# A change to a kernel

A Trainium2 kernel in raw Bass. Each change is traced through the code before it is run; then its result is given, and at the end why.

## The inputs

From the reference program:

~~~python
kernel_name = 'mk_xattn_ffn_d2_seqx_r4_88db03'
~~~

The reference program's inputs, by name, type and shape:

~~~text
x: float32 [8, 512, 256]
ctx_1024: float32 [8, 512, 256]
mask_BxS2_bf1: bool [8, 512]
L0_xattn_Wq: float32 [256, 256]
L0_xattn_bq: float32 [256]
L0_xattn_Wk: float32 [256, 256]
L0_xattn_bk: float32 [256]
L0_xattn_Wv: float32 [256, 256]
L0_xattn_bv: float32 [256]
L0_xattn_Wo: float32 [256, 256]
L0_xattn_bo: float32 [256]
L0_ffn_gate_w: float32 [16, 256]
L0_ffn_e_bias: float32 [16]
L0_ffn_gate_proj: float32 [16, 128, 256]
L0_ffn_up_proj: float32 [16, 128, 256]
L0_ffn_down_proj: float32 [16, 256, 128]
L0_ffn_shared_gate_w: float32 [128, 256]
L0_ffn_shared_up_w: float32 [128, 256]
L0_ffn_shared_down_w: float32 [256, 128]
L1_xattn_gm: float32 [256]
L1_xattn_bm: float32 [256]
L1_xattn_gl: float32 [256]
L1_xattn_bl: float32 [256]
L1_xattn_Wq: float32 [256, 1024]
L1_xattn_Wk: float32 [256, 1024]
L1_xattn_Wv: float32 [256, 1024]
L1_xattn_Wo: float32 [1024, 256]
L1_ffn_gate_w: float32 [8, 256]
L1_ffn_w_gate: float32 [8, 256, 352]
L1_ffn_w_up: float32 [8, 256, 352]
L1_ffn_w_down: float32 [8, 352, 256]
L1_ffn_sw_gate: float32 [256, 704]
L1_ffn_sw_up: float32 [256, 704]
L1_ffn_sw_down: float32 [704, 256]
~~~

## The kernel

This version passes the check below. Parts that the changes do not touch are left out, as marked.

~~~python
from contextlib import ExitStack
import concourse.bass as bass
from concourse import mybir
P = 128
B, S, D = 8, 512, 256
TPB = S // P
NT = B * TPB
DC = D // P
EPS = 1e-5
H0 = 16
HD0 = D // H0
STRIDE = 16
KPH = S // STRIDE
SCALE0 = HD0 ** -0.5
E0, G0, I0 = 16, 4, 128
PG0 = E0 // G0
TOPG0, TOPK0 = 2, 4
N0 = E0 + 1
H1, HD1 = 16, 64
INNER = H1 * HD1
KEYS = 2 * S
NKT = KEYS // P
SCALE1 = HD1 ** -0.5
NPAIR = H1 // 2
NQUAD = H1 // 4
MASKED = 1.0e30
E1, F1, NS1 = 8, 352, 2
TOPK1 = 2
FCH1 = [(f, min(P, F1 - f)) for f in range(0, F1, P)]
NBLK = (B * S * TOPK1 + E1 * (P - 1)) // P
ROUTE_SCALE = 2.5
F32 = mybir.dt.float32
F32R = mybir.dt.float32r
U8 = mybir.dt.uint8
ALU = mybir.AluOpType
ACT = mybir.ActivationFunctionType
AX = mybir.AxisListType
HI, LO = 0, 1
PASSES = [(LO, HI), (HI, LO), (HI, HI)]
class Counted:
    def __init__(self, sem, base=0):
        self.sem, self.base, self.n = sem, base, 0
    def done(self, instruction, by=1):
        instruction.then_inc(self.sem, by)
        self.n += by
        return self.base + self.n
    def now(self):
        return self.base + self.n
def scope(nc, ctx):
    def sb(name, shape, dt=F32):
        return ctx.enter_context(nc.sbuf_tensor(name, shape, dt))
    def ps(name, shape, dt=F32):
        return ctx.enter_context(nc.psum_tensor(name, shape, dt))
    taken = []
    def sem(name):
        taken.append(nc.alloc_semaphore(name=name))
        return taken[-1]
    def give_back():
        if taken:
            nc.clear_and_free_semaphores(taken)
            nc.all_engine_barrier()
    ctx.callback(give_back)
# ... lines 63 to 69 stand in the diff
    dve.wait_ge(s["stats"], n * TPB + TPB)
    dve.memset(ve[:, :], 0.0).then_inc(s["cleared"], 1)
    for t in range(TPB):
        dve.bn_aggr(mv[:, t, :], st[:, t, :]).then_inc(s["moments"], 1)
    dve.wait_ge(s["moments"], n * TPB + TPB)
    dve.wait_ge(s["cleared"], n + 1)
    dve.tensor_scalar(ve[:, :], mv[:, :, 1], EPS, None, ALU.add).then_inc(s["var"], 1)
    dve.wait_ge(s["sd"], n + 1)
    dve.reciprocal(rs[:, :], ve[:, :]).then_inc(s["rstd"], 1)
    dve.wait_ge(s["rstd"], n + 1)
    for t in range(TPB):
        dve.tensor_scalar(dst(t), src(t), mv[:, t, 0:1], rs[:, t:t + 1], ALU.subtract,
                          ALU.mult).then_inc(s["xhat"], 1)
def ln_scalar(act, s, n, ve):
    act.wait_ge(s["var"], n + 1)
    act.activation(ve[:, :], ve[:, :], ACT.Sqrt).then_inc(s["sd"], 1)
def for_batches(eng, emit):
    for k in range(2):
        emit(k, 0, k)
    with eng.Fori(1, B // 2 - 1) as i:
        for k in range(2):
            emit(2 * i + k, i, k)
    for k in range(2):
        emit(B - 2 + k, B // 2 - 1, k)
def layer0_attention(nc, io, res, ident):
    with ExitStack() as ctx:
        sb, ps, sem = scope(nc, ctx)
        xT = sb("a_xT", [P, DC, B * S])
        cT = sb("a_cT", [P, DC, B * S])
        with ExitStack() as inner:
            sb1, ps1, sem1 = scope(nc, inner)
            cin = sb1("a_cin", [P, 2, TPB, D])
            xh = sb1("a_xh", [P, 2, TPB, D])
            ahead = sb1("a_ahead", [P, 4])
            st = sb1("a_st", [P, TPB, 6])
            mv = sb1("a_mv", [P, TPB, 2])
            ve = sb1("a_ve", [P, TPB])
            rs = sb1("a_rs", [P, TPB])
            px = [ps1(f"a_px{k}", [P, DC, S]) for k in range(2)]
            pc = [ps1(f"a_pc{k}", [P, DC, S]) for k in range(2)]
            x_in = [sem1(f"a_x_in{k}") for k in range(2)]
            c_in = [sem1(f"a_c_in{k}") for k in range(2)]
            ls = ln_sems(sem1, "a")
            x_turned, c_turned, x_out, c_out = (sem1(f"a_{n}") for n in ("x_turned", "c_turned", "x_out", "c_out"))
            with nc.Block() as block:
                @block.sync
                def _(sp):
                    def load(b, k):
                        sp.dma_start(res[:, bass.ds(b * TPB, TPB), :],
                                     io["x"][bass.ds(b, 1)].rearrange("b (t p) d -> p (b t) d", p=P)
                                     ).then_inc(x_in[k], 16)
                    def emit(b, i, k):
                        if not (isinstance(b, int) and b >= B - 2):
                            sp.wait_ge(ls["xhat"], TPB * (b + 1))
                            load(b + 2, k)
                    load(0, 0)
                    load(1, 1)
                    for_batches(sp, emit)
                @block.gpsimd
                def _(pool):
                    with pool.Fori(0, B // 2) as i:
                        for k in range(2):
                            b = 2 * i + k
                            pool.wait_ge(c_out, b + 1)
                            for t in range(TPB):
                                hpt = P // KPH
                                pool.dma_start(cin[:, k, t, :],
                                               io["ctx"][bass.ds(b, 1)].rearrange(
                                                   "b (j h) d -> (b h) j d", h=STRIDE)[t * hpt:(t + 1) * hpt]
                                               ).then_inc(c_in[k], 16)
                @block.vector
                def _(dve):
                    for k in range(2):
                        dve.memset(ahead[:, k:k + 1], 0.0).then_inc(x_out, 1)
                    def normalise(b, i, k):
                        dve.wait_ge(x_in[k], 16 * i + 16)
                        ln_vector(dve, ls, b, lambda t: res[:, bass.ds(b * TPB + t, 1), :].rearrange(
                            "p a d -> p (a d)"), st, mv, ve, rs, lambda t: xh[:, k, t, :])
                    def emit(b, i, k):
                        if not (isinstance(b, int) and b == B - 1):
# ... lines 150 to 155 left out
                def _(act):
                    for k in range(2):
                        act.copy(ahead[:, 2 + k:3 + k], ident[:, 0:1]).then_inc(c_out, 1)
                    def emit(b, i, k):
                        if not (isinstance(b, int) and b == B - 1):
# ... lines 161 to 184 left out
        with ExitStack() as inner:
# ... lines 186 to 206 left out
            (w_in, own_ready, bqs_ready, k_done, k_ready, v_done, v_ready, vk_turned, vk_ready, q_done, q_ready,
             s_done, max_ready, shifted, exp_ready, sum_ready, rcp_ready, probs_ready, p_turned, p_ready, pv_done,
             o_ready, y_done, y_added, biased) = (sem2("a_" + n) for n in (
                 "w_in own_ready bqs_ready k_done k_ready v_done v_ready vk_turned vk_ready q_done q_ready s_done "
                 "max_ready shifted exp_ready sum_ready rcp_ready probs_ready p_turned p_ready pv_done o_ready "
                 "y_done y_added biased").split())
            def known(b, *values):
                return isinstance(b, int) and b in values
            with nc.Block() as block:
                @block.sync
                def _(sp):
                    for n in "qkvo":
                        sp.dma_start(w[n][:, :, :], io[f"w{n}0"]).then_inc(w_in, 16)
                    for n in "qkv":
                        sp.dma_start(bias[n][:, :], io[f"b{n}0"]).then_inc(w_in, 16)
                    sp.dma_start(bo[:, :], io["bo0"].partition_broadcast(P)).then_inc(w_in, 16)
                @block.gpsimd
                def _(pool):
# ... lines 225 to 232 left out
                    pool.wait_ge(w_in, 128)
# ... lines 234 to 238 left out
                def _(pe):
# ... lines 240 to 287 left out
                    pe.wait_ge(w_in, 128)
# ... lines 289 to 332 left out
                def _(dve):
                    dve.wait_ge(w_in, 128)
# ... lines 335 to 396 left out
                def _(act):
                    act.wait_ge(w_in, 128)
# ... lines 399 to 438 left out
def moe_routes(nc, io, res, ident, XH, Wt, tag, E, route, rows=None):
    with ExitStack() as ctx:
# ... lines 441 to 444 left out
        st = sb(f"{tag}_st", [P, TPB, 6])
# ... lines 446 to 456 left out
        with nc.Block() as block:
# ... lines 458 to 462 left out
            def _(dve):
                def emit(b, i, k):
                    if not (isinstance(b, int) and b < 2):
# ... lines 466 to 484 left out
            def _(act):
                for k in range(2):
                    act.copy(ahead[:, 2 + k:3 + k], ident[:, 0:1]).then_inc(x_copied, 1)
                def emit(b, i, k):
                    if not (isinstance(b, int) and b == B - 1):
# ... lines 490 to 502 left out
            def _(pe):
# ... lines 504 to 516 left out
                def emit(b, i, k):
                    if not (isinstance(b, int) and b == B - 1):
# ... lines 519 to 609 left out
def moe_experts(nc, io, res, ident, XH, Wt, tag, NX, F, source=None, skip=0, column=0, beside=Nothing()):
# ... lines 611 to 618 left out
    with ExitStack() as ctx:
# ... lines 620 to 656 left out
        with nc.Block() as block:
            @block.sync
            def _(sp):
                def load(e, first=False):
                    if not first:
# ... lines 662 to 722 left out
            def _(act):
                def split(e, j):
                    act.wait_ge(d_done, e * UPE - UPE + AHEAD if not isinstance(e, int) or e > 1 else AHEAD)
# ... lines 726 to 731 left out
                def emit(e, j, u, last):
# ... lines 733 to 741 left out
                    if u == 1 and not (isinstance(e, int) and e == NX - 1):
# ... lines 743 to 745 left out
            def _(pool):
# ... lines 747 to 754 left out
                def emit(e, j, u, last):
# ... lines 756 to 761 left out
                    if u == 1 and not (isinstance(e, int) and e == NX - 1):
# ... lines 763 to 974 left out
def layer1_blocks(nc, io, ident, bexp, xslots, yslots):
    with ExitStack() as ctx:
# ... lines 977 to 992 left out
        w_in = [sem(f"b_w_in{e}") for e in range(E1)]
# ... lines 994 to 1005 left out
        def within(j, lo, hi):
            return not isinstance(j, int) or lo <= j <= hi
        with nc.Block() as block:
# ... lines 1009 to 1025 left out
            def _(pool):
                for e in range(E1):
                    pool.wait_ge(w_in[e], 48)
# ... lines 1029 to 1074 left out
            def _(act):
                for e in range(E1):
                    act.dma_start(wgu[:, e, :, :], io["r1_gu"][:, e]).then_inc(w_in[e], 16)
                    act.dma_start(wd[:, e, 0:2, :], io["r1_d"][e, 0:2 * P].rearrange("(f p) d -> p f d", p=P)
                                  ).then_inc(w_in[e], 16)
                    act.dma_start(wd[0:F1 - 2 * P, e, 2, :], io["r1_d"][e, 2 * P:F1]).then_inc(w_in[e], 16)
# ... lines 1081 to 1135 left out
def layer1_keys_in(nc, io, res, ident, kv, wsp, mb):
    with ExitStack() as ctx:
# ... lines 1138 to 1140 left out
        st = sb("c_st", [P, 2, TPB, 6])
# ... lines 1142 to 1152 left out
        (gb_in, w_in, m_in, m_ready, stats, moments, var, sd, rstd, xhat, turned, y_done, y_hi, y_lo, wq_hi,
         wq_lo, wq_out, m_out) = (sem("c_" + n) for n in (
             "gb_in w_in m_in m_ready stats moments var sd rstd xhat turned y_done y_hi y_lo wq_hi wq_lo wq_out "
# ... lines 1156 to 1158 left out
        with nc.Block() as block:
            @block.sync
            def _(sp):
# ... lines 1162 to 1169 left out
                def emit(b, i, k):
                    if not (isinstance(b, int) and b >= B - 2):
# ... lines 1172 to 1181 left out
            def _(pool):
# ... lines 1183 to 1190 left out
                pool.wait_ge(w_in, 48)
                for q in range(NQUAD):
# ... lines 1193 to 1201 left out
                    pool.dma_start(wsp[q].rearrange("p a w c n -> p (a w c n)"),
# ... lines 1203 to 1206 left out
            def _(act):
                for m, n in enumerate("kvq"):
                    act.dma_start(wr[:, m, :, :], io[f"w{n}1"]).then_inc(w_in, 16)
# ... lines 1210 to 1212 left out
                def emit(b, i, k):
                    if isinstance(b, int) and b == 0:
                        root(0)
                        act.wait_ge(gb_in, 16)
                    if not (isinstance(b, int) and b == B - 1):
                        root(b + 1)
                    if not (isinstance(i, int) and i == 0):
# ... lines 1220 to 1229 left out
            def _(dve):
                def normalise(b, i, k):
# ... lines 1232 to 1250 left out
                    if not (isinstance(b, int) and b < 2):
# ... lines 1252 to 1256 left out
                def emit(b, i, k):
                    if isinstance(b, int) and b == 0:
                        normalise(0, 0, 0)
                    if not (isinstance(b, int) and b == B - 1):
# ... lines 1261 to 1267 left out
            def _(pe):
                def emit(b, i, k):
                    pe.wait_ge(xhat, 2 * TPB * (b + 1))
                    if not (isinstance(i, int) and i == 0):
# ... lines 1272 to 1289 left out
def misc_uses(g0, parity):
    last = isinstance(g0, int) and g0 >= NSTEP - 1
# ... lines 1292 to 1294 left out
def use_before(st):
    if isinstance(st.g, int):
# ... lines 1297 to 1303 left out
def uses_of(st):
    if isinstance(st.g, int):
        if st.g == -1:
            return PROLOGUE
        if st.g in (0, NSTEP - 1, NSTEP):
            return misc_uses(st.g, st.parity)
    return misc_uses(None, st.parity)
def use(st, name):
    return use_before(st) + uses_of(st).index(name) + 1
def order(st):
    if isinstance(st.g, int) and st.g == -1:
        return [(u, 0) for u in PROLOGUE] + [("c", c) for c in (2, 0, 1)] + [("S", c) for c in range(4 * TPB)] + [("N", 0)]
    uses = uses_of(st)
    epilogue = isinstance(st.g, int) and st.g == NSTEP
    out = []
    for u in WHOLE[st.parity]:
        if u in SHARED:
            if u in uses:
                out.append((u, 0))
        elif u[:2] in ("ST", "PV"):
            if not epilogue:
                out.append((u[:2], int(u[2:])))
        elif u[0] == "r":
            if "den" in uses:
                out.append(("r", int(u[1:])))
        elif u[0] in "cSN":
            if "K0" in uses:
                out.append((u[0], int(u[1:] or 0)))
        elif not epilogue:
            out.append((u, 0))
    return out
def for_steps(eng, emit, unroll_halves=False):
    emit(Step(-1, 1, None))
    emit(Step(0, 0, 0, 0, 0, 0))
    def four(b, h):
        for off in range(1, 5):
            emit(Step(8 * b + 4 * h + off, off % 2, 4 * b + 2 * h + off // 2, b, h, off))
    with eng.Fori(0, B - 1) as b:
        if unroll_halves:
            four(b, 0)
            four(b, 1)
        else:
            with eng.Fori(0, 2) as h:
                four(b, h)
    four(B - 1, 0)
    for off in range(1, 4):
        emit(Step(NSTEP - 4 + off, off % 2, NSTEP // 2 - 2 + off // 2, B - 1, 1, off))
    emit(Step(NSTEP, 0, NSTEP // 2, B - 1, 1, 4))
def layer1_pairs(nc, io, res, ident, kv_d, wsp, mb):
    with ExitStack() as ctx:
        sb, ps, sem = scope(nc, ctx)
        kv = sb("d_kv", [P, 2, DC, KEYS], F32R)
        W = [sb(f"d_W{k}", [P, 2, 3, DC, 256], F32R) for k in range(2)]
        K1, K2 = ([[sb(f"d_{n}{j}{h}", [P, KEYS], F32R) for h in range(2)] for j in range(2)] for n in ("K1", "K2"))
        Q0, Q1, Q2 = ([[sb(f"d_{n}{j}{h}", [P, S], F32R) for h in range(2)] for j in range(2)]
                      for n in ("Q0", "Q1", "Q2"))
        V = [sb(f"d_V{k}", [P, NKT, 256]) for k in range(2)]
        pr = sb("d_pr", [P, 4, 2, S])
        acc = sb("d_acc", [P, 2, 2, S])
        osb = sb("d_osb", [P, 2, S])
        rb = sb("d_rb", [P, S])
        OT = sb("d_OT", [P, 2, S])
        Wo = sb("d_Wo", [P, NPAIR, D])
        nm2 = sb("d_nm2", [P, 2, 8, 2])
        nm = sb("d_nm", [P, 2, 8])
        ones = sb("d_ones", [P, HD1])
        onerow = sb("d_onerow", [1, KEYS], F32R)
        ahead = sb("d_ahead", [P, 8])
        pT = [ps(f"d_pT{k}", [P, 2, S]) for k in range(2)]
        pS = ps("d_pS", [P, 2, S])
        pO = ps("d_pO", [P, S])
        pm = ps("d_pm", [P, S])
        (set_up, set_rows, wo_in, kv_in, misc_done, misc_read, k_hi, q_hi, s_done, max_done, m_done, m_copied,
         st_done, exp_done, pv_done, acc_done, o_copied, ot_done, r_done) = (sem("d_" + n) for n in (
             "set_up set_rows wo_in kv_in misc_done misc_read k_hi q_hi s_done max_done m_done m_copied st_done "
             "exp_done pv_done acc_done o_copied ot_done r_done").split())
        w_in = [sem(f"d_w_in{k}") for k in range(2)]
        mask_in = [sem(f"d_mask_in{k}") for k in range(2)]
        copied = sem("d_copied")
        own = (slice(0, HD1), slice(HD1, P))
        other = (slice(HD1, P), slice(0, HD1))
# ... lines 1385 to 1391 stand in the diff
            return (st.parity + 1) % 2, st.g + 1, st.by2 + (1 if st.parity else 0)
        with nc.Block() as block:
# ... lines 1394 to 1409 stand in the diff
                    for what, _ in order(st):
                        if what == "Q":
                            if first or st.off == 0:
                                bb = 0
                            elif st.batch_half == 1 and st.off == 3:
                                bb = st.b + 1
                            elif st.batch_half == 1 and st.off == 4:
                                bb = st.b + 1
                            else:
                                bb = st.b
                            sp.wait_ge(q_hi, 2 * gp + 1)
                            for h in range(2):
                                sp.dma_start(K2[j][h][row0[h] + 1:row0[h] + 2, :].bitcast(F32),
                                             mb[bass.ds(bb, 1), :]).then_inc(mask_in[j], 16)
                        if what == "K1":
                            if not first and not st.parity and st.off:
                                k = 1 if st.off == 2 else 0
                                nq = (2 * st.batch_half + (3 if st.off == 2 else 4)) % NQUAD
                                sp.wait_ge(misc_done, use(st, what))
                                if not (isinstance(st.g, int) and st.g >= NSTEP - 4):
                                    sp.dma_start(W[k][:, :, :, :, :].bitcast(F32), wsp[nq]).then_inc(w_in[k], 16)
                                if st.batch_half == 1 and st.off == 2 and not isinstance(st.b, int):
                                    sp.dma_start(kv[:, :, :, :].bitcast(F32), kv_d[bass.ds(st.b + 1, 1)].rearrange(
                                        "b p a c n -> (b p) a c n")).then_inc(kv_in, 16)
                            if not first and st.off == 0:
                                sp.wait_ge(misc_done, use(st, what))
                                sp.dma_start(W[0][:, :, :, :, :].bitcast(F32), wsp[2]).then_inc(w_in[0], 16)
# ... lines 1437 to 1450 stand in the diff
                        n = use(st, name)
                        if not (isinstance(n, int) and n == 1):
                            pe.wait_ge(misc_read, n - 1)
                    if first or st.off == 0:
                        wk = 0
                    else:
                        wk = {1: 1, 2: 1, 3: 0, 4: 0}[st.off]
                    def project(w, i):
                        for c in range(DC):
                            for n, (wp, xp) in enumerate(PASSES):
                                last = pe.matmul(pm[:, :], W[wk][:, wp, w, c, j * P:(j + 1) * P],
                                                 kv[:, xp, c, i * S:(i + 1) * S], start=(c == 0 and n == 0),
                                                 stop=(c == DC - 1 and n == len(PASSES) - 1))
                        last.then_inc(misc_done, 1)
                    def outputs(par, s, tt, vb):
                        pe.wait_ge(exp_done, tt + 1 + 2)
                        for h in range(2):
                            last = pe.matmul(pO[own[h], :], V[vb][:, s, par * P + h * HD1:par * P + (h + 1) * HD1],
                                             pr[:, s % PT, h, :], start=(s == 0), stop=(s == NKT - 1),
                                             skip_group_check=True)
                        last.then_inc(pv_done, 1)
                    if not first:
                        vb_now = {0: 0, 1: 0, 2: 1, 3: 1, 4: 0}[st.off]
                    for what, n in order(st):
                        if what in ("K0", "K1"):
                            bank(what)
                            project(0, int(what[1]))
                        elif what == "Q":
                            bank(what)
                            if first:
                                pe.wait_ge(kv_in, 16)
                                pe.wait_ge(w_in[0], 16)
                            elif st.off in (1, 3):
                                pe.wait_ge(w_in[wk], 16 * (2 * st.b + st.batch_half) + (16 if st.off == 1 else 32))
                                if st.off == 3:
                                    pe.wait_ge(kv_in, 16 * (st.b + st.batch_half + 1))
                            project(2, 1)
                        elif what[0] == "V":
                            i = int(what[1])
                            bank(what)
                            for t in range(2):
                                kt = 2 * i + t
                                for c in range(DC):
                                    for m, (xp, wp) in enumerate(PASSES):
                                        last = pe.matmul(pm[:, t * 256:(t + 1) * 256],
                                                         kv[:, xp, c, kt * P:(kt + 1) * P], W[wk][:, wp, 1, c, :],
                                                         start=(c == 0 and m == 0),
                                                         stop=(c == DC - 1 and m == len(PASSES) - 1))
# ... lines 1499 to 1504 stand in the diff
                                if not first:
                                    pe.wait_ge(m_copied, 2 * gp)
                            if n == 8:
                                pe.wait_ge(copied, NCOPY * gp + NCOPY)
                            if n > 1:
                                pe.wait_ge(max_done, 17 * gp + n - 1)
# ... lines 1511 to 1516 stand in the diff
                                    last = pe.matmul(pS[row0[h]:row0[h] + 1, 0, qt * P:(qt + 1) * P],
                                                     nm[:, q, h * TPB + qt:h * TPB + qt + 1], ident[:, :],
                                                     start=True, stop=True)
                            last.then_inc(m_done, 1)
                        elif what == "ST":
                            s = n
                            if s == 0:
                                pe.wait_ge(m_copied, 2 * st.g + 2)
                                prev = Step(-1, 1, None) if isinstance(st.g, int) and st.g == 0 else (
                                    Step(0, 0, 0) if isinstance(st.g, int) and st.g == 1 else
                                    Step(st.g - 1, 1 - st.parity, None))
                                pe.wait_ge(misc_read, use(prev, "K1"))
                            pe.wait_ge(exp_done, T + s + 1)
                            for h in range(2):
                                pe.matmul(pT[s % 2][:, h, :], K1[q][h][:, s * P:(s + 1) * P], Q1[q][h][:, :],
                                          start=True, stop=False)
                                last = pe.matmul(pT[s % 2][:, h, :], K2[q][h][:, s * P:(s + 1) * P], Q2[q][h][:, :],
                                                 start=False, stop=True)
                            last.then_inc(st_done, 1)
                        elif what == "PV":
                            if n == 0:
                                pe.wait_ge(o_copied, st.g + 1)
                            outputs(q, n, T + n, vb_now)
                        elif what == "den":
                            bank(what)
                            pe.wait_ge(acc_done, 7 * st.g + 7)
                            for h in range(2):
                                last = pe.matmul(pm[own[h], :], ones[:, :], acc[:, 1 - q, h, :],
                                                 start=True, stop=True, skip_group_check=True)
                            last.then_inc(misc_done, 1)
                        elif what[0] == "Y":
                            i = int(what[1])
                            bank(what)
                            pe.wait_ge(ot_done, st.g + 2)
                            wo = Wo[:, bass.ds(4 * st.batch_half + st.off - 1, 1), :].rearrange("p a d -> p (a d)")
                            for t in range(2):
                                tt = 2 * i + t
                                last = pe.matmul(pm[:, t * D:(t + 1) * D], OT[:, 1 - q, tt * P:(tt + 1) * P], wo,
                                                 start=True, stop=True)
                            last.then_inc(misc_done, 1)
                for_steps(pe, emit)
            @block.scalar
            def _(act):
                for k in range(2):
                    act.copy(ahead[:, k:k + 1], ident[:, 0:1]).then_inc(exp_done, 1)
                act.copy(ahead[:, 2:3], ident[:, 0:1]).then_inc(o_copied, 1)
                def emit(st):
                    first = isinstance(st.g, int) and st.g == -1
                    j, gp, by2 = pair(st)
                    q = st.parity
                    for what, n in order(st):
                        if what in ("K0", "K1"):
                            i = int(what[1])
                            act.wait_ge(misc_done, use(st, what))
                            for h in range(2):
                                act.copy(K1[j][h][own[h], i * S:(i + 1) * S], pm[own[h], :]).then_inc(k_hi, 1)
                        elif what == "c" and n < 2:
                            half = slice(n * S, (n + 1) * S)
                            for h in range(2):
                                act.wait_ge(k_hi, 4 * gp + 2 * n + h + 1)
                                act.copy(K2[j][h][own[h], half], K1[j][h][own[h], half].bitcast(F32)
                                         ).then_inc(copied, 1)
                        elif what == "Q":
                            act.wait_ge(misc_done, use(st, what))
                            if not (isinstance(st.g, int) and st.g <= 0):
                                act.wait_ge(st_done, NKT * st.g)
                            for h in range(2):
                                act.mul(Q1[j][h][own[h], :], pm[own[h], :], SCALE1).then_inc(q_hi, 1)
                        elif what == "c":
                            for q_, rows in ((Q0, own), (Q1, other)):
                                for h in range(2):
                                    act.wait_ge(q_hi, 2 * gp + h + 1)
                                    act.copy(q_[j][h][rows[h], :], Q1[j][h][own[h], :].bitcast(F32)).then_inc(copied, 1)
                        elif what[0] == "V":
                            i = int(what[1])
                            vb = 0 if first else {1: 1, 3: 0}[st.off]
                            act.wait_ge(misc_done, use(st, what))
                            if not first:
                                act.wait_ge(pv_done, NKT * st.g + PT)
                            act.copy(V[vb][:, 2 * i:2 * i + 2, :].rearrange("p a n -> p (a n)"), pm[:, :]
                                     ).then_inc(misc_read, 1)
                        elif what == "M":
                            act.wait_ge(m_done, st.g + 1)
                            act.copy(Q2[q][0][row0[0]:row0[0] + 1, :], pS[row0[0]:row0[0] + 1, 0, :]
# ... lines 1601 to 1617 left out
            def _(dve):
                for k in range(2):
                    dve.memset(ahead[:, 3 + k:4 + k], 0.0).then_inc(ot_done, 1)
                def emit(st):
                    j, gp, by2 = pair(st)
                    q = st.parity
                    for what, n in order(st):
# ... lines 1625 to 1647 left out
                        elif what == "M":
                            dve.wait_ge(m_done, st.g + 1)
                            dve.tensor_copy(Q2[q][1][row0[1]:row0[1] + 1, :], pS[row0[1]:row0[1] + 1, 0, :]
# ... lines 1651 to 1669 left out
            def _(pool):
                for j in range(2):
                    for h in range(2):
                        for b_ in (K2, Q0, Q2):
                            pool.memset(b_[j][h][:, :].bitcast(F32), 0.0).then_inc(set_up, 1)
                pool.memset(onerow[:, :].bitcast(F32), 1.0).then_inc(set_up, 1)
                pool.memset(ones[:, :], 1.0).then_inc(set_up, 1)
                pool.memset(ahead[:, 6:7], 0.0).then_inc(pv_done, PT)
                pool.memset(ahead[:, 7:8], 0.0).then_inc(acc_done, 7)
                def emit(st):
                    if isinstance(st.g, int) and st.g in (-1, NSTEP):
                        return
                    q = st.parity
                    for s in range(1, NKT):
                        T = NKT * st.g + s
                        pool.wait_ge(exp_done, T + 1 + 2)
                        if s == 1:
                            if not (isinstance(st.g, int) and st.g < 2):
# ... lines 1688 to 1695 left out
def layer1_attention(nc, io, res, ident):
    kv = nc.dram_tensor("kv_split", (B, P, 2, DC, KEYS), F32, kind="Internal").ap()
    wsp = nc.dram_tensor("w_split", (NQUAD, P, 2, 3, DC, 256), F32, kind="Internal").ap()
    mb = nc.dram_tensor("mask_bias", (B, KEYS), F32, kind="Internal").ap()
    layer1_keys_in(nc, io, res, ident, kv, wsp, mb)
    layer1_pairs(nc, io, res, ident, kv, wsp, mb)
# ... lines 1702 to 1728 left out
def laid_out(np, a):
# ... lines 1730 to 1742 left out
    z["wo1"] = _rows(a["L1_xattn_Wo"])
# ... lines 1744 to 1759 left out
    arrays, io = {}, {}
    for name, a in laid_out(_np, {k: _np.asarray(v) for k, v in inputs.items()}).items():
        arrays[f"in_{name}_dram"] = a
        io[name] = nc.dram_tensor(f"in_{name}_dram", a.shape, _mybir.dt.from_np(a.dtype), kind="ExternalInput").ap()
# ... lines 1764 to 1767 left out
~~~

## The check

Each version is built for the chip and then run in the instruction-level simulator with its race detector on. The run must end, and the outputs must be finite and agree with the reference within bounds. A version can fail by a data race, a semaphore race, a deadlock, NaN or inf, wrong values, a read of memory that it has not written, or a refusal by the build. The simulator fills memory that was never written with NaN and refuses most reads of bytes that still belong to an earlier tile.

## Change 1, to the kernel above

~~~diff
--- before.py
+++ after.py
@@ -63,7 +63,6 @@
     return sb, ps, sem
 def ln_sems(sem, tag):
     return {n: sem(f"{tag}_{n}") for n in ("stats", "cleared", "moments", "var", "sd", "rstd", "xhat")}
-LN_STATS, LN_ONE = TPB, 1
 def ln_vector(dve, s, n, src, st, mv, ve, rs, dst):
     for t in range(TPB):
         dve.bn_stats(st[:, t, :], src(t)).then_inc(s["stats"], 1)
@@ -1385,7 +1384,6 @@
         row0 = (HD1, 0)
         NCOPY = 8
         PT = 4
-        tiles = {h: h for h in range(2)}
         def pair(st):
             if isinstance(st.g, int) and st.g == -1:
                 return 0, 0, 0
@@ -1394,16 +1392,18 @@
             @block.sync
             def _(sp):
                 sp.dma_start(kv[:, :, :, :].bitcast(F32), kv_d[0]).then_inc(kv_in, 16)
-                for k in range(2):
-                    sp.dma_start(W[k][:, :, :, :, :].bitcast(F32), wsp[k]).then_inc(w_in[k], 16)
-                sp.dma_start(Wo[:, :, :], io["wo1"]).then_inc(wo_in, 16)
+                sp.dma_start(W[0][:, :, :, :, :].bitcast(F32), wsp[0]).then_inc(w_in[0], 16)
                 sp.wait_ge(set_up, 14)
                 for j in range(2):
                     for h in range(2):
-                        sp.dma_start(K2[j][h][row0[h]:row0[h] + 1, :].bitcast(F32), onerow[:, :].bitcast(F32)).then_inc(set_rows, 16)
+                        sp.dma_start(K2[j][h][row0[h]:row0[h] + 1, :].bitcast(F32), onerow[:, :].bitcast(F32)
+                                     ).then_inc(set_rows, 16)
                         for q in (Q0, Q2):
-                            sp.dma_start(q[j][h][row0[h] + 1:row0[h] + 2, :].bitcast(F32), onerow[:, 0:S].bitcast(F32)).then_inc(set_rows, 16)
+                            sp.dma_start(q[j][h][row0[h] + 1:row0[h] + 2, :].bitcast(F32),
+                                         onerow[:, 0:S].bitcast(F32)).then_inc(set_rows, 16)
                 sp.wait_ge(set_rows, 12 * 16)
+                sp.dma_start(W[1][:, :, :, :, :].bitcast(F32), wsp[1]).then_inc(w_in[1], 16)
+                sp.dma_start(Wo[:, :, :], io["wo1"]).then_inc(wo_in, 16)
                 def emit(st):
                     j, gp, by2 = pair(st)
                     first = isinstance(st.g, int) and st.g == -1
@@ -1437,14 +1437,9 @@
                 for_steps(sp, emit, unroll_halves=True)
             @block.tensor
             def _(pe):
-                pe.wait_ge(set_rows, 12 * 16)
-                pe.wait_ge(set_up, 14)
-                pe.wait_ge(wo_in, 16)
                 def emit(st):
                     first = isinstance(st.g, int) and st.g == -1
                     j, gp, by2 = pair(st)
-                    nq = 0 if first else (gp_quad := None)
-                    names = uses_of(st)
                     T = None if first else NKT * st.g
                     q = st.parity
                     def bank(name):
@@ -1499,6 +1494,9 @@
                             last.then_inc(misc_done, 1)
                         elif what == "S":
                             m, h, qt = n // 8, n // TPB % 2, n % TPB
+                            if n == 0 and first:
+                                pe.wait_ge(set_up, 14)
+                                pe.wait_ge(set_rows, 12 * 16)
                             if n == 0:
                                 pe.wait_ge(copied, NCOPY * gp + 6)
                                 pe.wait_ge(mask_in[j], 32 * by2 + 32)
@@ -1511,6 +1509,8 @@
                             pe.matmul(pS[:, n % 2, :], Q0[j][h][:, qt * P:(qt + 1) * P],
                                       K2[j][h][:, m * S:(m + 1) * S], start=True, stop=True).then_inc(s_done, 1)
                         elif what == "M":
+                            if isinstance(st.g, int) and st.g == 0:
+                                pe.wait_ge(wo_in, 16)
                             pe.wait_ge(max_done, 17 * st.g + 17)
                             for h in range(2):
                                 for qt in range(TPB):
~~~

### Trace

1. The diff, hunk by hunk.
 - Hunk 1 drops `LN_STATS, LN_ONE`, two module names.
 - Hunk 2 drops `tiles`, a local dict.
 - Hunk 3 (sync queue) keeps the `kv` and `W[0]` loads first. It moves the `W[1]` load (`w_in[1]`) and the `Wo` load (`wo_in`) behind `sp.wait_ge(set_rows, 12 * 16)`. The row DMAs are only re-wrapped.
 - Hunk 4 (tensor queue) removes the opening waits on `set_rows` 192, `set_up` 14 and `wo_in` 16, and the locals `nq` and `names`.
 - Hunk 5 places the `set_up` and `set_rows` waits before the first "S" matmul of the prologue.
 - Hunk 6 places the `wo_in` wait at "M" of step 0.

2. Removed names. `LN_STATS`, `LN_ONE`, `tiles`, `nq` and `names` have no use in any printed line. The local `nq` that the sync block uses is assigned there by `nq = (2 * st.batch_half + ...) % NQUAD`. The tensor block computes `wk` instead. Left-out lines cannot be inspected, but nothing printed breaks.

3. `W[1]` arrives later: can a matmul read it early? `wk` is 0 in the prologue and at `off == 0`, so `W[1]` is first read at step 1 (`off` 1). There "Q" waits `w_in[wk]` for 16 * (2*0 + 0) + 16 = 16, the full count of one load. Step 3 waits `w_in[0]` for 32, which is the prologue load plus the `wsp[2]` load issued at step 0. Step 5 (half 1, `off` 1) waits `w_in[1]` for 16*(0+1)+16 = 32, the second load. The counts are unchanged by the move, since each load still increments its own semaphore once.

4. Could the new sync order block itself? The sync queue waits `set_up` for 14. The pool queue gives 2*2*3 = 12 memset increments, plus `onerow` and `ones`, which makes 14, and it waits for nothing before them. Then 4 * (1 + 2) = 12 DMAs of 16 give 192 on `set_rows`. Meanwhile the tensor queue may project in the prologue. No cycle forms: sync depends on pool, and the tensor queue depends on both at "S".

5. `Wo`: its reader is "Y", with index `4 * st.batch_half + st.off - 1`. At step 0 that index would be -1, so "Y" must begin at step 1 (index 0). "M" of step 0 is on the same queue and precedes step 1, so `wo_in` 16 is met before the first "Y". `misc_uses` is left out, but the index shows the intent. `ones` is read in "den", after the prologue's "S" and hence after `set_up` 14.

6. The tensor queue's own reads of the initialised buffers: the first "S" matmul reads `Q0[0][0]` and `K2[0][0]`, and hunk 5 waits for both semaphores before it. "ST" of step 0 reads `Q2` and comes later on the same queue. These reads are covered.

7. Did any other queue depend on the removed opening waits? The prologue chain was: tensor waits `set_up` 14 and `set_rows` 192, then projects and increments `misc_done`. Scalar waits `misc_done` and then writes. So every scalar write of the prologue stood behind all of the pool memsets that increment `set_up`. Now the waits come after the projections. The first "Q" waits only these:
 - `pe.wait_ge(kv_in, 16)`
 - `pe.wait_ge(w_in[0], 16)`

 Both are incremented by DMAs that the sync queue issues before `sp.wait_ge(set_up, 14)`. They carry no pool progress.

8. Scalar in the prologue, st.g = -1, where `pair` gives j = 0, gp = 0. "Q" waits `misc_done` for the use and writes `Q1[0][h]` with `q_hi` + 1. `order` puts ("c", 2), ("c", 0), ("c", 1) after the uses and before all "S". ("c", 2) runs `act.wait_ge(q_hi, 2 * gp + h + 1)`, that is 1 and 2, then `act.copy(q_[j][h][rows[h], :], ...)`. With `q_` = `Q0` and `rows` = `own`, that writes `Q0[0][0]` partitions 0 to 63. ("c", 0) waits `k_hi` for 1 and 2, then writes `K2[0][h][own[h], 0:512]`. ("c", 1) waits 3 and 4 and writes columns 512 to 1023.

9. The pool side: `for b_ in (K2, Q0, Q2): pool.memset(b_[j][h][:, :].bitcast(F32), 0.0).then_inc(set_up, 1)` covers all 128 partitions of `Q0[0][0]` and `K2[0][0]`, `own[h]` included. Does anything order these memsets before the scalar copies? The scalar block opens with three `ahead` copies and `def emit`; it never waits for `set_up` in its printed lines, which include every branch up to "M". `q_hi` and `k_hi` are its own increments, and `misc_done` is the tensor queue's, which now has no pool ancestor at that point. `pv_done` is incremented by the pool after its memsets, but in its printed lines scalar waits for it only under `if not first`.

10. Could the vector queue supply the missing edge through `misc_read`, which `bank` awaits? Its opening lines hold only memsets of `ahead` with `ot_done`; lines 1625 to 1647 are left out. Nothing printed gives vector any wait on `set_up`. The hidden branch is not guessed at, and it remains the one place where an edge could lie.

11. Does the preceding block order them? The pool memsets are in the same `nc.Block()` as the scalar copies, so the end of the preceding block comes before both. The engines are independent processors that synchronise only through semaphores, as the Trainium skill says in its big-picture page. The memsets together cover 4*1024 + 8*512 = 8192 columns. The `kv` and `W[0]` loads and projections may take longer in a given run, but elapsed time is no ordering. If the copy landed first, the memset would zero the projected rows as well.

12. The row DMAs against scalar: they write rows `row0[h]` and `row0[h] + 1`, that is 64 and 65 for h = 0, and 0 and 1 for h = 1. These lie outside `own[h]`, so they do not meet the scalar copies to `Q0` and `K2`. The mask DMA into `K2` sits on the sync queue behind both waits. Neither adds a fault.

13. Weighing. The loads, counts and tensor reads hold. The lost edge is pool memset to scalar copy on `Q0[0][h]` and `K2[0][h]`, a write against a write with no semaphore chain between them, on every schedule. The detector should report it before any wrong value reaches an output. The forecast is a data race, with the unseen vector lines as the only reservation.

Verdict before the run: it fails with a data race (chance of passing: 8 in 100).

### Result

The version failed with a data race.

~~~text
RaceCondition: Single-core race (core 0)
WRITE(d_Q200) without proper synchronization with prior op WRITE(d_Q200) which is Pool instruction #260, but this WRITE is only synchronized with Pool instructions through #257.
Prior Instruction I-9995 :  PL Memset out=[dt.float32@d_Q200_set:[[512, 128], [1, 512]]] mode=Const constant=0  update:S[d_set_up]++1
Current Instruction I-8976 : DVE TensorScalarPtr wait:S[d_q_hi]>=1 out=[dt.float32r@d_Q200_set:[[512, 64], [1, 512]]] in=[dt.float32@d_pm_set:[[512, 64], [1, 512]], 0.125, dt.float32@d_Q100_set:[[512, 64], [1, 512]]] op0=AluOpType.mult reverse0=False op1=AluOpType.subtract reverse1=False apply_transpose=False is_tensor_scalar_addr=False is_scalar_tensor_tensor=True is_tensor_tensor_scan=False negate_second_output=False 
~~~

## Trying a fix

Steps 7 and 9 found the lost pool ordering; step 10 left vector open. Here vector I-8976, released by d_q_hi>=1, writes d_Q200 but is ordered only through pool #257, not memset #260. Scalar has the same gap on Q0 and K2, so both writers need set_up at 14.

~~~diff
--- before.py
+++ after.py
@@ -1561,4 +1561,5 @@
                     act.copy(ahead[:, k:k + 1], ident[:, 0:1]).then_inc(exp_done, 1)
                 act.copy(ahead[:, 2:3], ident[:, 0:1]).then_inc(o_copied, 1)
+                act.wait_ge(set_up, 14)
                 def emit(st):
                     first = isinstance(st.g, int) and st.g == -1
@@ -1619,4 +1620,5 @@
                 for k in range(2):
                     dve.memset(ahead[:, 3 + k:4 + k], 0.0).then_inc(ot_done, 1)
+                dve.wait_ge(set_up, 14)
                 def emit(st):
                     j, gp, by2 = pair(st)
~~~

All 14 pool increments now precede every scalar and vector write of the prologue, while the projections remain free to start first. Pool waits for nothing before those increments, so no cycle forms. The row DMAs may now overlap the copies, but they touch rows outside own[h]. The remaining risk is another ordering in left-out lines that rested on the removed set_rows or wo_in wait. Chance of passing: 88 in 100.

The patched version passed the check.

The pass confirms that the two waits close the race in the simulator; the patched version was not run on a chip. The patch cures the fault. "the projections remain free to start first" holds only for the first use of `pm`: at each later use `bank` waits `misc_read` for a copy out of `pm`, by scalar or vector, and both now wait for `set_up`. "every scalar and vector write of the prologue" is too wide: the `ahead` writes precede the waits. Scalar's K1 copies, which need no memset, now wait too. "both writers need set_up at 14" is right about the order, but the reported vector write does not need a wait of its own: it waits for `q_hi`, which scalar increments after its own new wait. Neither wait was tested alone; the tensor queue's opening is another place.

## Why change 1 failed

The deciding rule is in the Trainium skill's big-picture page: engines are ordered only by semaphores, and unsynchronised access to the same memory is a real hazard. Before the change, the tensor queue's opening `pe.wait_ge(set_up, 14)` protected both writers by inheritance, through `misc_done` and then `q_hi` or `k_hi`. A chip can be harmed: a late memset would zero projected rows (not run).

The trace in hindsight. The forecast was right, and steps 7 to 9 decided it. The trace named scalar copies into Q0 and K2, while the message names a vector write into Q2 that hung on the same broken chain. The Q0 and K2 pairs lack the order in the printed lines too, but none was reported; the patched version closes them with scalar's own wait. Step 13 was thus too narrow in giving the lost edge as pool to scalar alone. Step 7 was too wide in "every scalar write of the prologue": the three `ahead` copies wait for nothing. The 8192 columns of step 11 leave out the memsets of `onerow` and `ones`.

Step 10 left the unseen vector lines open: the result shows that they gave no such order ahead of the reported write, and that a racing write is issued by that engine. The pass of the patched version also fits what steps 3 to 6 found on loads and counts.

To carry over. When a wait is removed or moved later on one queue, list the other queues that inherited its order through that queue's increments, and check each of their reads and writes of the memory that the wait guarded for an order that remains.
